# A change to a kernel

A Trainium2 kernel in Tile. Each change is traced through the code before it is run; then its result is given, and at the end why.

## The inputs

From the reference program:

~~~python
kernel_name = 'mk_adaln_d1_jaxref_r4_bb4f68'
~~~

The reference program's inputs, by name, type and shape:

~~~text
L0_attn_x: float32 [8, 2048, 256]
L0_attn_Wq: float32 [256, 1024]
L0_attn_Wk: float32 [256, 1024]
L0_attn_Wv: float32 [256, 1024]
L0_attn_Wo: float32 [1024, 256]
L0_attn_Wa: float32 [256, 16]
L0_attn_ba: float32 [16]
L0_ffn_gate_W: float32 [256, 8]
L0_ffn_gate_b: float32 [8]
L0_ffn_expert_W: float32 [8, 256, 256]
L0_ffn_expert_b: float32 [8, 256]
L0_c: float32 [8, 256]
L0_wmod: float32 [256, 1536]
~~~

## The kernel

This version passes the check below. Parts that the changes do not touch are left out, as marked.

~~~python
from contextlib import ExitStack
import concourse.bass as bass
import concourse.tile as tile
from concourse import mybir
from concourse.masks import make_identity
from concourse._compat import with_exitstack
F32 = mybir.dt.float32
AF = mybir.ActivationFunctionType
ALU = mybir.AluOpType
AX = mybir.AxisListType
P = 128
C = 128
G = 2
GT = G * C
DH = 64
LN_EPS = 1e-5
ATTN_EPS = 1e-6
DECAY_SHIFT = 2.0
# ... lines 19 to 24 stand in the diff
    tc: tile.TileContext,
    x: bass.AP,
    wq: bass.AP,
    wk: bass.AP,
    wv: bass.AP,
    wo: bass.AP,
    wa: bass.AP,
    ba: bass.AP,
    gate_w: bass.AP,
    gate_b: bass.AP,
    expert_w: bass.AP,
    expert_b: bass.AP,
    c: bass.AP,
    wmod: bass.AP,
    out: bass.AP,
):
    nc = tc.nc
    B, N, D = x.shape
    F = wq.shape[1]
    H = F // DH
    NP = H // 2
# ... lines 46 to 51 stand in the diff
    def mm_tile(name):
        return psum.tile([P, 512], F32, tag="mm", name=name, bufs=3)
    def sm_tile(name):
        return psum.tile([P, 4, C], F32, tag="sm", name=name, bufs=2)
    def sc_tile(name):
        return psum.tile([P, 4, C], F32, tag="sc", name=name, bufs=3)
    nc.scalar.preload_act_table_set("natural_log_exp_and_others")
    ident = cpool.tile([P, P], F32, tag="ident", name="ident")
    make_identity(nc, ident)
    ones = cpool.tile([P, P], F32, tag="ones", name="ones")
    nc.gpsimd.memset(ones, 1.0)
    sel = cpool.tile([P, 2, 32], F32, tag="sel", name="sel")
    nc.gpsimd.memset(sel, 0.0)
    for u in range(2):
        for q in range(2):
            nc.gpsimd.memset(sel[q * DH : (q + 1) * DH, u, 2 * q + u : 2 * q + u + 1], 1.0)
# ... lines 68 to 79 stand in the diff
        return t
    silu = cpool.tile([B, D], F32, tag="silu", name="silu")
    nc.vector.tensor_scalar(silu, c_sb, -80.0, None, ALU.max)
    nc.scalar.activation(silu, silu, AF.Exp, scale=-1.0)
    nc.vector.tensor_scalar(silu, silu, 1.0, None, ALU.add)
    nc.vector.reciprocal(silu, silu)
    nc.vector.tensor_mul(silu, silu, c_sb)
    pt = mm_tile("pt_silu")
    for k in range(KD):
        nc.tensor.transpose(pt[:, k * B : (k + 1) * B], silu[:, k * P : (k + 1) * P], ident[:B, :B])
    siluT = cpool.tile([P, KD, B], F32, tag="siluT", name="siluT")
    nc.vector.tensor_copy(siluT.rearrange("p k b -> p (k b)"), pt[:, : KD * B])
    modT = {}
    with tc.tile_pool(name="early", bufs=1) as early:
        wmod_sb = early.tile([P, KD, 4, D], F32, tag="wmod_sb", name="wmod_sb")
        for n in range(2):
            for k in range(KD):
# ... lines 97 to 102 stand in the diff
            modT[which] = t
            for half in range(KD):
                col = (n * KD + half) * B
                for k in range(KD):
                    nc.tensor.matmul(
                        pm[:, col : col + B],
                        wmod_sb[:, k, n, half * P : (half + 1) * P],
                        siluT[:, k, :],
                        start=(k == 0),
                        stop=(k == KD - 1),
                    )
            nc.vector.tensor_scalar(
                t.rearrange("p k b -> p (k b)"),
                pm[:, n * KD * B : (n + 1) * KD * B],
                float(n % 2),
# ... lines 118 to 123 stand in the diff
        nc.sync.dma_start(
            out=xt, in_=x[b, g * GT : (g + 1) * GT, :].rearrange("(c p) d -> p c d", p=P)
        )
        return xt
    wa_raw = weights(wa, H, "wa_raw", nc.scalar)
    wa_sb = cpool.tile([P, KD, 32], F32, tag="wa_sb", name="wa_sb")
    nc.gpsimd.memset(wa_sb, 0.0)
    bias_a = cpool.tile([G * 32, 1], F32, tag="bias_a", name="bias_a")
    nc.gpsimd.memset(bias_a, 0.0)
    for k in range(KD):
# ... lines 134 to 137 left out
    for r in range(2 * G):
        row = (r // 2) * 32 + (r % 2) * NP
        nc.sync.dma_start(
            out=bias_a[row : row + NP, :],
            in_=ba.rearrange("(j q o) -> q j o", q=2, o=1)[r % 2],
        )
    wq_sb = weights(wq, F, "wq_sb", nc.sync)
    wk_sb = weights(wk, F, "wk_sb", nc.scalar)
    wv_sb = weights(wv, F, "wv_sb", nc.sync)
    wo_sb = cpool.tile([P, NP, D], F32, tag="wo_sb", name="wo_sb")
# ... lines 148 to 153 left out
                    :, :, u, :
                ],
                in_=wo_v[u, q],
            )
# ... lines 158 to 193 stand in the diff
        for i, xt in enumerate(sides):
            for ch in range(G):
                st = wk2.tile([P, 6], F32, tag="st", name=f"st_{tag}_{i}_{ch}", bufs=4)
                nc.vector.bn_stats(st, xt[:, ch, :])
                nc.vector.bn_aggr(mv[:, i * G + ch, :], st)
        v = wk2.tile([P, 2 * G], F32, tag="lnv", name=f"lnv_{tag}")
        y = wk2.tile([P, 2 * G], F32, tag="lny", name=f"lny_{tag}")
        n = k * G
        nc.vector.tensor_scalar(v[:, :n], mv[:, :n, 1], LN_EPS, None, ALU.add)
        nc.scalar.activation(y[:, :n], v[:, :n], AF.Ln)
        nc.scalar.activation(y[:, :n], y[:, :n], AF.Exp, scale=-0.5)
        return sides, mv, v, y, n
    def norm_rows(stats, tag):
        sides, mv, v, y, n = stats
        t = wk2.tile([P, 2 * G], F32, tag="lnt", name=f"lnt_{tag}")
        nc.vector.tensor_mul(t[:, :n], v[:, :n], y[:, :n])
        nc.vector.tensor_mul(t[:, :n], t[:, :n], y[:, :n])
        nc.vector.tensor_scalar(t[:, :n], t[:, :n], -0.5, 1.5, ALU.mult, ALU.add)
        nc.vector.tensor_mul(y[:, :n], y[:, :n], t[:, :n])
        rows = []
# ... lines 214 to 220 stand in the diff
                )
                rows[-1].append(r)
        return rows
    def modulated(rows, b, shift, scale, tag):
        pn = mm_tile(f"pn_{tag}")
        for ch in range(G):
            for half in range(KD):
                nc.tensor.transpose(
                    pn[:, half * GT + ch * C : half * GT + (ch + 1) * C],
                    rows[ch][:, half * P : (half + 1) * P],
                    ident,
                )
        hT = wk2.tile([P, KD, GT], F32, tag=f"hT{shift}", name=f"hT_{tag}")
        for half in range(KD):
            nc.scalar.activation(
                hT[:, half, :],
                pn[:, half * GT : (half + 1) * GT],
                AF.Identity,
                bias=modT[shift][:, half, b : b + 1],
                scale=modT[scale][:, half, b : b + 1],
            )
        return hT
    def project(hT, nm, tag):
# ... lines 244 to 246 left out
        for jj in range(0, NP, 2):
# ... lines 248 to 257 left out
            low = wk2.tile([P, 2 * GT], F32, tag="low", name=f"low{nm}_{tag}_{jj}", bufs=2)
# ... lines 259 to 264 left out
    def decays(hT, tag):
# ... lines 266 to 279 left out
        nc.scalar.activation(e, e, AF.Exp, scale=-1.0)
        nc.scalar.activation(e, e, AF.Ln, bias=1.0)
        nc.vector.tensor_sub(e, e, y)
        le = wk2.tile([R2, 2, C], F32, tag="le", name=f"le_{tag}", bufs=2)
        nc.vector.tensor_tensor_scan(le[:, 0, :], ones[:R2, :C], e, 0.0, ALU.mult, ALU.add)
        nc.scalar.activation(le[:, 1, :], le[:, 0, :], AF.Exp, scale=-1.0)
        led = dram.tile([2, R2, C], F32, tag="led", name=f"led_{tag}")
        nc.sync.dma_start(out=led.rearrange("n r t -> r n t"), in_=le)
        left = wk2.tile([R2, C], F32, tag="left", name=f"left_{tag}", bufs=1)
# ... lines 289 to 291 left out
        nc.scalar.activation(a, e, AF.Exp, scale=-1.0)
        ad = dram.tile([H, G, C], F32, tag="ad", name=f"ad_{tag}")
        for ch in range(G):
            nc.sync.dma_start(out=ad[:, ch, :], in_=a[ch * 32 : ch * 32 + H, :])
        return le, left, led, ad
    def by_token(le, left, tag):
        pc = mm_tile(f"pc_{tag}")
        nc.tensor.transpose(pc[:, :R2], le[:, 0, :], ident[:R2, :R2])
        nc.tensor.transpose(pc[:, R2 : 2 * R2], left, ident[:R2, :R2])
        lt = wk2.tile([P, 2, G, 32], F32, tag="lt", name=f"lt_{tag}")
        nc.vector.tensor_copy(lt.rearrange("p n c r -> p (n c r)"), pc[:, : 2 * R2])
        return lt
    def spread_pairs(dst, src):
        for q in range(2):
            nc.sync.dma_start(
                out=dst[q * DH : (q + 1) * DH],
                in_=src[q * NP : (q + 1) * NP].partition_broadcast(DH),
            )
    def chunk_decays(led, lt, ch, tag):
        dec = wk2.tile([P, H, C], F32, tag="dec", name=f"dec_{tag}", bufs=2)
        nc.sync.dma_start(out=dec, in_=led[0, ch * 32 : ch * 32 + H, :].partition_broadcast(P))
        el = wk2.tile([P, NP, C], F32, tag="el", name=f"el_{tag}", bufs=2)
        spread_pairs(el, led[1, ch * 32 : ch * 32 + H, :])
        yield dec, el
        nc.gpsimd.affine_select(
            out=dec, in_=dec, compare_op=ALU.is_ge, fill=1e30, base=0,
            pattern=[[0, H], [1, C]], channel_multiplier=-1,
        )
        for h in range(H):
            nc.scalar.activation(
                dec[:, h, :], dec[:, h, :], AF.Exp, scale=-1.0, bias=lt[:, 0, ch, h : h + 1]
            )
            if h % 4 == 3:
                yield
# ... lines 326 to 332 stand in the diff
            nc.vector.tensor_tensor_scan(
                zz[:, j, :],
                at[:, j, :],
                kT[:, j, :],
                0.0 if z is None else z[:, j : j + 1],
                ALU.mult,
                ALU.add,
            )
            if j % 2:
                nc.vector.tensor_copy(z_new[:, j - 1 : j + 1], zz[:, j - 1 : j + 1, GT - 1])
                yield
    def denominators(qT, zz, tag):
        pd = mm_tile(f"pd_{tag}")
        for u in range(2):
            for g in range(4):
                nc.tensor.matmul(
                    pd[g * 32 : (g + 1) * 32, :GT],
# ... lines 350 to 360 left out
        for ch in range(G):
            rb = wk2.tile([P, NP, C], F32, tag="rb", name=f"rb_{tag}_{ch}", bufs=2)
# ... lines 363 to 375 left out
    class Chunk:
        def __init__(self, cur, ch, S, last, gt, tag):
            self.xt, self.hT, self.qT, self.kT, self.lt = (
                cur.xt, cur.hT, cur.qT, cur.kT, cur.lt
            )
            self.dec, self.el = cur.dec_el[ch]
            self.whole, self.rb = cur.whole[ch], cur.rb[ch]
            self.ch, self.S, self.last, self.gt, self.tag = ch, S, last, gt, tag
            self.tok = slice(ch * C, (ch + 1) * C)
            self.oT = wk2.tile([P, NP, C], F32, tag="oT", name=f"oT_{tag}", bufs=1)
        def scores(self, half):
            sc = [sc_tile(f"sc_{self.tag}_{half}_{q}") for q in range(2)]
            for i in range(4):
                for q in range(2):
                    rows = slice(q * DH, (q + 1) * DH)
                    nc.tensor.matmul(
                        sc[q][:, i, :],
                        self.kT[rows, half * 4 + i, self.tok],
                        self.qT[rows, half * 4 + i, self.tok],
                        start=True,
                        stop=True,
                    )
            for q in range(2):
                w4 = self.dec[:, q * NP + half * 4 : q * NP + half * 4 + 4, :]
                nc.vector.tensor_mul(w4, sc[q], w4)
        def keys(self):
            if self.last:
                return
            self.kd = wk2.tile([P, H, DH], F32, tag="kd", name=f"kd_{self.tag}", bufs=1)
            for i in range(2):
                pk = mm_tile(f"pk_{self.tag}_{i}")
                for j in range(4):
                    nc.tensor.transpose(
                        pk[:, j * P : (j + 1) * P], self.kT[:, i * 4 + j, self.tok], ident
                    )
                nc.vector.tensor_mul(
                    self.kd[:, i * 8 : (i + 1) * 8, :].rearrange("p (j q) d -> p j q d", q=2),
                    pk.rearrange("p (j q d) -> p j q d", q=2, d=DH),
                    self.lt[:, 1, self.ch, :H]
                    .rearrange("p (q j) -> p j q", q=2)[:, i * 4 : i * 4 + 4, :]
                    .unsqueeze(3)
                    .to_broadcast([P, 4, 2, DH]),
# ... lines 418 to 424 stand in the diff
                    pv,
                    self.hT[:, k, self.tok],
                    wv_sb[:, k, i * 512 : (i + 1) * 512],
                    start=(k == 0),
                    stop=(k == KD - 1),
                )
            nc.scalar.copy(self.v[:, i * 512 : (i + 1) * 512], pv)
        def from_state(self):
            self.po = [sm_tile(f"po_{self.tag}_{u}") for u in range(2)]
            if self.S is None:
                return
            for i in range(NP // 2):
                for u in range(2):
                    for q in range(2):
                        rows = slice(q * DH, (q + 1) * DH)
                        to = slice((q ^ u) * DH, ((q ^ u) + 1) * DH)
                        nc.tensor.matmul(
                            self.po[u][to, i, :],
                            self.S[rows, 2 * i + u, :],
                            self.el[rows, 2 * i + u, :],
                            start=(i == 0),
                            stop=False,
                            skip_group_check=True,
                        )
        def outputs(self, u):
            po = self.po[u]
            for i in range(NP // 2):
                for half in range(2):
                    j = 2 * i + u
                    q = half ^ u
                    h = 2 * j + q
                    nc.tensor.matmul(
                        po[half * DH : (half + 1) * DH, i, :],
                        self.v[:, h * DH : (h + 1) * DH],
                        self.dec[:, q * NP + j, :],
                        start=(self.S is None and i == 0),
                        stop=True,
                        skip_group_check=True,
                    )
            def pairs(t):
                return t.rearrange("p (g u) t -> p g u t", u=2)[:, :, u, :]
            nc.vector.tensor_mul(pairs(self.oT), po, pairs(self.rb))
        def state(self):
            if self.last:
                return None
            S_new = wk2.tile([P, NP, DH], F32, tag="S", name=f"S_{self.tag}")
# ... lines 471 to 487 left out
            if self.S is None:
# ... lines 489 to 492 left out
        def project(self):
            pw = mm_tile(f"pw_{self.tag}")
            for j in range(NP):
                nc.tensor.matmul(
                    pw[:, :D], self.oT[:, j, :], wo_sb[:, j, :], start=(j == 0), stop=(j == NP - 1)
                )
# ... lines 499 to 522 stand in the diff
            gateb_sb.unsqueeze(1).to_broadcast([P, G, E]),
        )
        nc.vector.tensor_scalar(p, p, SCORE_MIN, None, ALU.max)
# ... lines 526 to 602 stand in the diff
            self.tag = f"{self.b}_{self.g}"
            self.xt = load_x(self.b, self.g)
            self.dec_el, self.whole, self.rb = [None] * G, [None] * G, [None] * G
            self.last = self.g == NG - 1
    def advance(gen, k=1):
        for _ in range(k):
            if gen is not None:
                next(gen, None)
    def decayed_queries(x, ch):
        if x.g == 0 and ch == 0:
            return
        el = x.dec_el[ch][1]
        x.whole[ch] = wk2.tile([P, NP], F32, tag="whole", name=f"whole_{x.tag}_{ch}", bufs=3)
# ... lines 616 to 738 stand in the diff
    "L0_c", "L0_wmod",
]
_OUTS = [((8, 2048, 256), "float32")]
def kernel(**inputs):
# ... lines 743 to 749 left out
    for name in _INS:
        a = _np.ascontiguousarray(inputs[name])
        arrays[f"in_{name}_dram"] = a
        args.append(
            nc.dram_tensor(
# ... lines 755 to 757 left out
    for i, (shape, dtype) in enumerate(_OUTS):
        dt = _mybir.dt.from_np(_np.dtype(dtype))
        args.append(nc.dram_tensor(f"out_{i}_dram", shape, dt, kind="ExternalOutput").ap())
# ... lines 761 to 764 left out
~~~

## The check

Each version is built for the chip and then run in the instruction-level simulator with its race detector on. The run must end, and the outputs must be finite and agree with the reference within bounds. A version can fail by a data race, a semaphore race, a deadlock, NaN or inf, wrong values, a read of memory that it has not written, or a refusal by the build. The simulator fills memory that was never written with NaN and refuses most reads of bytes that still belong to an earlier tile. Tile gives a tile its slot at its first write; tiles of one tag take their slots in the order in which the code first writes them, while other ready work may be reordered; a deadlock over slots is found when the kernel is built. The race detector takes semaphore waits and drains, with what follows from them, as order. Queue order serves between TensorE's matmuls and transposes, except in the row-tile case below; on another engine it does not order a compute instruction's write after an earlier compute instruction's read, whatever the distance. It also counts as data races, when nothing orders them, two engines on one PSUM bank and 32-partition quadrant, reads included; two matmuls from different row tiles of one tiling mode into one bank and quadrant; and two Pool instructions in which different Q7 cores both read or both write the same 16 partitions, the cores being counted from each operand's start partition. A wait on an engine's compute instruction covers its earlier compute instructions. Most reads of SBUF or PSUM bytes last written under another tensor's name are refused, padding included.

## Change 1, to the kernel above

~~~diff
--- before.py
+++ after.py
@@ -19,6 +19,7 @@
 W_MIN = 0.1
 SCORE_MIN = 1e-4
 TOP_K = 2
+I32 = mybir.dt.int32
 @with_exitstack
 def adaln_block_kernel(
     ctx: ExitStack,
@@ -46,6 +47,11 @@
     KD = D // P
     E = gate_w.shape[1]
     NG = N // GT
+    UNITS = [(b, 0, NG) for b in range(B - 1)] + [(B - 1, 0, NG - 3), (B - 1, NG - 3, NG)]
+    def tiles_of(unit):
+        return (TOP_K * GT * (unit[2] - unit[1]) + E * (P - 1)) // P
+    MAX_TILES = max(tiles_of(u) for u in UNITS)
+    ROWS = E * N + E * P
     cpool = ctx.enter_context(tc.tile_pool(name="cpool", bufs=1))
     psum = ctx.enter_context(tc.tile_pool(name="psum", bufs=2, space=bass.MemoryType.PSUM))
     dram = ctx.enter_context(tc.tile_pool(name="dram", bufs=3, space=bass.MemoryType.DRAM))
@@ -68,12 +74,22 @@
     firsts = cpool.tile([P, G, E], F32, tag="firsts", name="firsts")
     for e in range(E):
         nc.vector.memset(firsts[:, :, e : e + 1], float(E - e))
+    before = cpool.tile([P, P], F32, tag="before", name="before")
+    nc.gpsimd.memset(before, 1.0)
+    nc.gpsimd.affine_select(
+        out=before, in_=before, compare_op=ALU.is_gt, fill=0.0, base=0,
+        pattern=[[1, P]], channel_multiplier=-1,
+    )
+    first_row = cpool.tile([P, E], F32, tag="first_row", name="first_row")
+    for e in range(E):
+        nc.vector.memset(first_row[:, e : e + 1], float(e * N))
+    count_int = cpool.tile([P, MAX_TILES], I32, tag="count_int", name="count_int")
+    nc.gpsimd.iota(count_int, pattern=[[1, MAX_TILES]], base=0, channel_multiplier=0)
+    count = cpool.tile([P, MAX_TILES], F32, tag="count", name="count")
+    nc.vector.tensor_copy(count, count_int)
     c_sb = cpool.tile([B, D], F32, tag="c_sb", name="c_sb")
     nc.sync.dma_start(out=c_sb, in_=c)
-    wgate_sb = cpool.tile([P, KD, 2, D], F32, tag="wgate_sb", name="wgate_sb")
     wmod_v = wmod.rearrange("(k p) (n s d) -> p k n s d", p=P, n=2, d=D)
-    for k in range(KD):
-        nc.scalar.dma_start(out=wgate_sb[:, k], in_=wmod_v[:, k, :, 2, :])
     def weights(ap, cols, name, eng):
         t = cpool.tile([P, ap.shape[0] // P, cols], F32, tag=name, name=name)
         eng.dma_start(out=t, in_=ap.rearrange("(k p) f -> p k f", p=P))
@@ -97,6 +113,9 @@
                 nc.scalar.dma_start(
                     out=wmod_sb[:, k, 2 * n : 2 * n + 2, :], in_=wmod_v[:, k, n, 0:2, :]
                 )
+        wgate_sb = early.tile([P, KD, 2, D], F32, tag="wgate_sb", name="wgate_sb")
+        for k in range(KD):
+            nc.scalar.dma_start(out=wgate_sb[:, k], in_=wmod_v[:, k, :, 2, :])
         pm = mm_tile("pm_mod")
         for n, which in enumerate((0, 1, 3, 4)):
             t = cpool.tile([P, KD, B], F32, tag=f"modT{which}", name=f"modT{which}")
@@ -118,6 +137,24 @@
                 None,
                 ALU.add,
             )
+        pg = mm_tile("pg")
+        for k in range(KD):
+            nc.tensor.matmul(
+                pg[:B],
+                siluT[:, k, :],
+                wgate_sb[:, k].rearrange("p n d -> p (n d)"),
+                start=(k == 0),
+                stop=(k == KD - 1),
+            )
+        sign = early.tile([B, 2 * D], F32, tag="sign", name="sign")
+        nc.vector.tensor_scalar(sign, pg[:B], 0.0, 2.0, ALU.is_ge, ALU.mult)
+        ab = early.tile([B, 2 * D], F32, tag="ab", name="ab")
+        nc.scalar.activation(ab, pg[:B], AF.Abs)
+        nc.vector.tensor_scalar(ab, ab, 0.25, None, ALU.max)
+        nc.vector.scalar_tensor_tensor(ab, sign, 1.0, ab, ALU.subtract, ALU.mult)
+        nc.vector.tensor_scalar(ab[:, D:], ab[:, D:], 1.0 / TOP_K, None, ALU.mult)
+        gates_d = dram.tile([B, 2 * D], F32, tag="gates_d", name="gates_d", bufs=1)
+        nc.sync.dma_start(out=gates_d, in_=ab)
     wk2 = ctx.enter_context(tc.tile_pool(name="wk2", bufs=2))
     def load_x(b, g):
         xt = wk2.tile([P, G, D], F32, tag="xt", name=f"xt_{b}_{g}", bufs=4)
@@ -158,36 +195,18 @@
     gate_sb = weights(gate_w, E, "gate_sb", nc.scalar)
     gateb_sb = cpool.tile([P, E], F32, tag="gateb_sb", name="gateb_sb")
     nc.sync.dma_start(out=gateb_sb, in_=gate_b.partition_broadcast(P))
-    ew_sb = cpool.tile([P, KD, E, D], F32, tag="ew_sb", name="ew_sb")
+    ew_d = dram.tile([E, P, KD + 1, D], F32, tag="ew_d", name="ew_d", bufs=1)
     for k in range(KD):
-        (nc.sync, nc.scalar)[k % 2].dma_start(
-            out=ew_sb[:, k], in_=expert_w[:, k * P : (k + 1) * P, :].rearrange("e p f -> p e f")
-        )
-    eb_sb = cpool.tile([E, D], F32, tag="eb_sb", name="eb_sb")
-    nc.sync.dma_start(out=eb_sb, in_=expert_b)
+        nc.scalar.dma_start(out=ew_d[:, :, k, :], in_=expert_w[:, k * P : (k + 1) * P, :])
+    for e in range(E):
+        nc.scalar.dma_start(out=ew_d[e, :, KD, :], in_=expert_b[e].partition_broadcast(P))
     nc.vector.tensor_scalar(bias_a, bias_a, DECAY_SHIFT, None, ALU.add)
     def gates(b):
-        col = wk2.tile([P, KD, P], F32, tag="gcol", name=f"gcol_{b}", bufs=1)
-        nc.gpsimd.tensor_copy(col, siluT[:, :, b : b + 1].to_broadcast([P, KD, P]))
-        pg = mm_tile(f"pg_{b}")
-        for n in range(2):
-            for k in range(KD):
-                nc.tensor.matmul(
-                    pg[:, n * D : (n + 1) * D],
-                    col[:, k, :],
-                    wgate_sb[:, k, n, :],
-                    start=(k == 0),
-                    stop=(k == KD - 1),
-                )
-        sign = wk2.tile([P, 2 * D], F32, tag="low", name=f"gsign_{b}")
-        nc.vector.tensor_scalar(sign, pg, 0.0, 2.0, ALU.is_ge, ALU.mult)
-        ab = wk2.tile([P, 2 * D], F32, tag="low", name=f"gabs_{b}")
-        nc.scalar.activation(ab, pg, AF.Abs)
-        nc.vector.tensor_scalar(ab, ab, 0.25, None, ALU.max)
-        gt = wk2.tile([P, 2 * D], F32, tag="gt", name=f"gt_{b}", bufs=2)
-        nc.vector.scalar_tensor_tensor(gt, sign, 1.0, ab, ALU.subtract, ALU.mult)
-        nc.vector.tensor_scalar(gt[:, D:], gt[:, D:], 1.0 / TOP_K, None, ALU.mult)
-        return gt.rearrange("p (n d) -> p n d", n=2)
+        gt = wk2.tile([P, 2, D], F32, tag="gt", name=f"gt_{b}", bufs=4)
+        nc.sync.dma_start(
+            out=gt.rearrange("p n d -> p (n d)"), in_=gates_d[b].partition_broadcast(P)
+        )
+        return gt
     def norm_stats(sides, tag):
         k = len(sides)
         mv = wk2.tile([P, 2 * G, 2], F32, tag="mv", name=f"mv_{tag}")
@@ -214,7 +233,7 @@
         for i, xt in enumerate(sides):
             rows.append([])
             for ch in range(G):
-                r = wk2.tile([P, D], F32, tag="lnn", name=f"lnn_{tag}_{i}_{ch}", bufs=4)
+                r = wk2.tile([P, D], F32, tag="lnn", name=f"lnn_{tag}_{i}_{ch}", bufs=6)
                 at = i * G + ch
                 nc.vector.tensor_scalar(
                     r, xt[:, ch, :], mv[:, at, 0:1], y[:, at : at + 1], ALU.subtract, ALU.mult
@@ -326,7 +345,7 @@
     def key_sums(kT, ad, z, tag):
         at = wk2.tile([P, NP, GT], F32, tag="at", name=f"at_{tag}", bufs=1)
         spread_pairs(at, ad.rearrange("h c t -> h (c t)"))
-        zz = wk2.tile([P, NP, GT], F32, tag="zz", name=f"zz_{tag}", bufs=1)
+        zz = at
         z_new = wk2.tile([P, NP], F32, tag="z", name=f"z_{tag}")
         yield zz, z_new
         for j in range(NP):
@@ -418,7 +437,7 @@
                 )
         def values(self, i):
             if i == 0:
-                self.v = wk2.tile([P, F], F32, tag="v", name=f"v_{self.tag}")
+                self.v = wk2.tile([P, F], F32, tag="v", name=f"v_{self.tag}", bufs=1)
             pv = mm_tile(f"pv_{self.tag}_{i}")
             for k in range(KD):
                 nc.tensor.matmul(
@@ -499,24 +518,24 @@
             dx = wk2.tile([P, D], F32, tag="dx", name=f"dx_{self.tag}", bufs=1)
             nc.vector.tensor_mul(dx, pw[:, :D], self.gt[:, 0, :])
             nc.gpsimd.tensor_add(self.xt[:, self.ch, :], self.xt[:, self.ch, :], dx)
-    def routing(h2T, tag):
+    def routing(x, unit):
+        tag = x.tag
         pg = mm_tile(f"pgate_{tag}")
         for ch in range(G):
             for k in range(KD):
                 nc.tensor.matmul(
                     pg[:, ch * E : (ch + 1) * E],
-                    h2T[:, k, ch * C : (ch + 1) * C],
+                    x.h2T[:, k, ch * C : (ch + 1) * C],
                     gate_sb[:, k, :],
                     start=(k == 0),
                     stop=(k == KD - 1),
                 )
         def small(nm, cols=E):
             return wk2.tile([P, G, cols], F32, tag=f"r{nm}", name=f"r{nm}_{tag}")
-        def wide(ap):
-            return ap.to_broadcast([P, G, E])
-        p, col, mark, taken, picked = (
-            small("p"), small("col", 1), small("mark"), small("taken"), small("picked"),
-        )
+        def wide(ap, cols=E):
+            return ap.to_broadcast([P, G, cols])
+        p, col, mark, top = small("p"), small("col", 1), small("mark"), small("top", TOP_K)
+        picks = wk2.tile([P, G, TOP_K, E], F32, tag="rpicks", name=f"rpicks_{tag}")
         nc.vector.tensor_add(
             p,
             pg[:, : G * E].rearrange("p (c e) -> p c e", c=G),
@@ -526,77 +545,201 @@
         nc.vector.tensor_reduce(col, p, AX.X, ALU.max)
         nc.vector.tensor_sub(p, p, wide(col))
         nc.scalar.activation(p, p, AF.Exp)
-        comb = small("comb")
-        yield comb
+        yield
         nc.vector.tensor_reduce(col, p, AX.X, ALU.add)
         nc.vector.reciprocal(col, col)
         nc.vector.tensor_mul(p, p, wide(col))
         for n in range(TOP_K):
             left = p if n == 0 else mark
+            best = top[:, :, n : n + 1]
             if n:
-                nc.vector.scalar_tensor_tensor(mark, picked, -2.0, p, ALU.mult, ALU.add)
-            nc.vector.tensor_reduce(col, left, AX.X, ALU.max)
-            nc.vector.tensor_tensor(mark, left, wide(col), ALU.is_equal)
+                nc.vector.scalar_tensor_tensor(
+                    mark, picks[:, :, 0, :], -2.0, p, ALU.mult, ALU.add
+                )
+            nc.vector.tensor_reduce(best, left, AX.X, ALU.max)
+            nc.vector.tensor_tensor(mark, left, wide(best), ALU.is_equal)
             nc.vector.tensor_mul(mark, mark, firsts)
             nc.vector.tensor_reduce(col, mark, AX.X, ALU.max)
-            one = picked if n == 0 else taken
-            nc.vector.tensor_tensor(one, mark, wide(col), ALU.is_equal)
-            if n:
-                nc.vector.tensor_add(picked, picked, taken)
+            nc.vector.tensor_tensor(picks[:, :, n, :], mark, wide(col), ALU.is_equal)
             yield
-        nc.vector.scalar_tensor_tensor(comb, p, W_MIN, picked, ALU.max, ALU.mult)
-        nc.vector.tensor_reduce(col, comb, AX.X, ALU.add)
+        both = small("both")
+        nc.gpsimd.tensor_add(both, picks[:, :, 0, :], picks[:, :, 1, :])
+        hist = wk2.tile([P, G + 1, E], F32, tag="hist", name=f"hist_{tag}")
+        if unit.hist is None:
+            nc.gpsimd.memset(hist[:, 0, :], 0.0)
+        else:
+            nc.gpsimd.tensor_copy(hist[:, 0, :], unit.hist[:, G, :])
+        for ch in range(G):
+            nc.gpsimd.tensor_add(hist[:, ch + 1, :], hist[:, ch, :], both[:, ch, :])
+        unit.hist = hist
+        nc.vector.tensor_scalar(top, top, W_MIN, None, ALU.max)
+        nc.vector.tensor_reduce(col, top, AX.X, ALU.add)
         nc.vector.reciprocal(col, col)
-        nc.vector.tensor_mul(comb, comb, wide(col))
+        here = slice((x.g - unit.first) * G, (x.g - unit.first + 1) * G)
+        nc.vector.tensor_mul(unit.weights[:, here, :], top, wide(col, TOP_K))
         yield
-    def experts(xt, h2T, comb, gt, b, g, tag):
-        acc = wk2.tile([P, G, D], F32, tag="acc", name=f"acc_{tag}")
-        pt = mm_tile(f"pct_{tag}")
-        for ch in range(G):
-            nc.tensor.transpose(pt[:E, ch * C : (ch + 1) * C], comb[:, ch, :], ident)
-        combT = wk2.tile([E, GT], F32, tag="combT", name=f"combT_{tag}")
-        nc.vector.tensor_copy(combT, pt[:E, :GT])
-        yield
-        pb = mm_tile(f"pb_{tag}")
-        for ch in range(G):
-            nc.tensor.matmul(
-                pb[:, ch * D : (ch + 1) * D],
-                combT[:, ch * C : (ch + 1) * C],
-                eb_sb,
-                start=True,
-                stop=True,
-            )
-        nc.scalar.copy(acc.rearrange("p c d -> p (c d)"), pb)
+        pr = mm_tile(f"prank_{tag}")
+        nc.tensor.matmul(
+            pr[:, : G * E], before, both.rearrange("p c e -> p (c e)"), start=True, stop=False
+        )
+        nc.tensor.matmul(
+            pr[:, : G * E],
+            ones,
+            hist[:, :G, :].rearrange("p c e -> p (c e)"),
+            start=False,
+            stop=True,
+        )
+        nc.vector.tensor_add(
+            mark,
+            pr[:, : G * E].rearrange("p (c e) -> p c e", c=G),
+            first_row.unsqueeze(1).to_broadcast([P, G, E]),
+        )
+        nc.vector.tensor_mul(picks, picks, mark.unsqueeze(2).to_broadcast([P, G, TOP_K, E]))
+        nc.vector.tensor_reduce(top, picks, AX.X, ALU.add)
+        nc.vector.tensor_copy(unit.rows[:, here, :], top)
         yield
         for ch in range(G):
-            for ee in range(0, E, 2):
-                pz = mm_tile(f"pz_{tag}_{ch}_{ee}")
-                for k in range(KD):
-                    nc.tensor.matmul(
-                        pz,
-                        h2T[:, k, ch * C : (ch + 1) * C],
-                        ew_sb[:, k, ee : ee + 2, :].rearrange("p e f -> p (e f)"),
-                        start=(k == 0),
-                        stop=(k == KD - 1),
+            for n in range(TOP_K):
+                at = (x.g - unit.first) * G + ch
+                nc.gpsimd.indirect_dma_start(
+                    out=unit.xrows[:, :],
+                    out_offset=bass.IndirectOffsetOnAxis(
+                        ap=unit.rows[:, at, n : n + 1], axis=0
+                    ),
+                    in_=x.rows[ch],
+                    in_offset=None,
+                )
+        yield
+    class Unit:
+        def __init__(self, n):
+            self.n = n
+            self.b, self.first, self.end = UNITS[n]
+            self.groups = self.end - self.first
+            self.tiles = tiles_of(UNITS[n])
+            self.hist = None
+            self.rows = wk2.tile([P, NG * G, TOP_K], I32, tag="rows", name=f"rows_{n}", bufs=4)
+            self.weights = wk2.tile(
+                [P, NG * G, TOP_K], F32, tag="weights", name=f"weights_{n}", bufs=4
+            )
+            self.xrows = dram.tile([ROWS, D], F32, tag="xrows", name=f"xrows_{n}", bufs=3)
+            self.yrows = dram.tile([ROWS, D], F32, tag="yrows", name=f"yrows_{n}", bufs=4)
+            self.xd = dram.tile([N, D], F32, tag="xd", name=f"xd_{n}", bufs=4)
+        def plan(self):
+            n, T = self.n, self.tiles
+            pl = mm_tile(f"plen_{n}")
+            nc.tensor.matmul(pl[:, :E], ones, self.hist[:, G, :], start=True, stop=True)
+            MT = N // P
+            steps = wk2.tile([P, E, MT], F32, tag="psteps", name=f"psteps_{n}", bufs=1)
+            nc.vector.scalar_tensor_tensor(
+                steps,
+                count[:, :MT].unsqueeze(1).to_broadcast([P, E, MT]),
+                float(P),
+                pl[:, :E].unsqueeze(2).to_broadcast([P, E, MT]),
+                ALU.mult,
+                ALU.is_lt,
+            )
+            num = wk2.tile([P, E], F32, tag="pnum", name=f"pnum_{n}", bufs=1)
+            nc.vector.tensor_reduce(num, steps, AX.X, ALU.add)
+            ends = wk2.tile([P, E], F32, tag="pends", name=f"pends_{n}", bufs=1)
+            nc.vector.tensor_tensor_scan(ends, ones[:, :E], num, 0.0, ALU.mult, ALU.add)
+            past = wk2.tile([P, T, E], F32, tag="ppast", name=f"ppast_{n}", bufs=1)
+            nc.vector.tensor_tensor(
+                past,
+                count[:, :T].unsqueeze(2).to_broadcast([P, T, E]),
+                ends.unsqueeze(1).to_broadcast([P, T, E]),
+                ALU.is_ge,
+            )
+            exp = wk2.tile([P, T], F32, tag="pexp", name=f"pexp_{n}", bufs=1)
+            nc.vector.tensor_reduce(exp, past, AX.X, ALU.add)
+            nc.vector.tensor_mul(past, past, num.unsqueeze(1).to_broadcast([P, T, E]))
+            row = wk2.tile([P, T], F32, tag="prow", name=f"prow_{n}", bufs=1)
+            nc.vector.tensor_reduce(row, past, AX.X, ALU.add)
+            nc.vector.tensor_sub(row, count[:, :T], row)
+            nc.vector.tensor_scalar(row, row, float(P), None, ALU.mult)
+            nc.vector.scalar_tensor_tensor(row, exp, float(N), row, ALU.mult, ALU.add)
+            nc.vector.tensor_scalar(exp, exp, float(E - 1), None, ALU.min)
+            self.table = wk2.tile([P, 2, T], I32, tag="ptable", name=f"ptable_{n}")
+            nc.vector.tensor_copy(self.table[:, 0, :], row)
+            nc.vector.tensor_copy(self.table[:, 1, :], exp)
+    class ExpertTile:
+        def __init__(self, unit, i):
+            self.unit, self.i, self.tag = unit, i, f"{unit.n}_{i}"
+        def load(self):
+            u = self.unit
+            self.row = nc.sync.value_load(
+                u.table[0:1, 0, self.i : self.i + 1], min_val=0, max_val=ROWS - P
+            )
+            e = nc.sync.value_load(u.table[0:1, 1, self.i : self.i + 1], min_val=0, max_val=E - 1)
+            self.x = wk2.tile([P, D], F32, tag="xg", name=f"xg_{self.tag}", bufs=4)
+            nc.sync.dma_start(out=self.x, in_=u.xrows[bass.ds(self.row, P), :])
+            self.w = wk2.tile([P, KD + 1, D], F32, tag="we", name=f"we_{self.tag}", bufs=3)
+            nc.sync.dma_start(
+                out=self.w, in_=ew_d[bass.ds(e, 1)].rearrange("o p k f -> (o p) k f")
+            )
+        def turn(self):
+            b = self.unit.b
+            pt = mm_tile(f"pxt_{self.tag}")
+            for k in range(KD):
+                nc.tensor.transpose(
+                    pt[:, k * P : (k + 1) * P], self.x[:, k * P : (k + 1) * P], ident
+                )
+            self.xT = wk2.tile([P, KD, P], F32, tag="xgT", name=f"xgT_{self.tag}")
+            for k in range(KD):
+                nc.scalar.activation(
+                    self.xT[:, k, :],
+                    pt[:, k * P : (k + 1) * P],
+                    AF.Identity,
+                    bias=modT[3][:, k, b : b + 1],
+                    scale=modT[4][:, k, b : b + 1],
+                )
+        def apply(self):
+            py = mm_tile(f"py_{self.tag}")
+            for k in range(KD):
+                nc.tensor.matmul(
+                    py[:, :D], self.xT[:, k, :], self.w[:, k, :], start=(k == 0), stop=(k == KD - 1)
+                )
+            y = wk2.tile([P, D], F32, tag="yg", name=f"yg_{self.tag}")
+            nc.vector.tensor_add(y, py[:, :D], self.w[:, KD, :])
+            nc.sync.dma_start(out=self.unit.yrows[bass.ds(self.row, P), :], in_=y)
+    class Combine:
+        def __init__(self, unit, g):
+            self.unit, self.g, self.tag = unit, g, f"{unit.n}_{g}"
+        def load(self):
+            u = self.unit
+            self.x = wk2.tile([P, G, D], F32, tag="xc", name=f"xc_{self.tag}", bufs=1)
+            nc.sync.dma_start(
+                out=self.x,
+                in_=u.xd[self.g * GT : (self.g + 1) * GT, :].rearrange("(c p) d -> p c d", p=P),
+            )
+            self.y = {}
+            for ch in range(G):
+                at = (self.g - u.first) * G + ch
+                for n in range(TOP_K):
+                    y = wk2.tile([P, D], F32, tag="yc", name=f"yc_{self.tag}_{ch}_{n}", bufs=4)
+                    nc.gpsimd.indirect_dma_start(
+                        out=y,
+                        out_offset=None,
+                        in_=u.yrows[:, :],
+                        in_offset=bass.IndirectOffsetOnAxis(ap=u.rows[:, at, n : n + 1], axis=0),
                     )
-                for e in range(2):
-                    nc.vector.scalar_tensor_tensor(
-                        acc[:, ch, :],
-                        pz[:, e * D : (e + 1) * D],
-                        comb[:, ch, ee + e : ee + e + 1],
-                        acc[:, ch, :],
-                        ALU.mult,
-                        ALU.add,
-                    )
-                if ee + 2 == E:
-                    nc.gpsimd.tensor_mul(acc[:, ch, :], acc[:, ch, :], gt[:, 1, :])
-                    nc.gpsimd.tensor_add(xt[:, ch, :], xt[:, ch, :], acc[:, ch, :])
-                if ee + 2 == E and ch == G - 1:
-                    nc.sync.dma_start(
-                        out=out[b, g * GT : (g + 1) * GT, :].rearrange("(c p) d -> p c d", p=P),
-                        in_=xt,
-                    )
-                yield
+                    self.y[ch, n] = y
+        def finish(self):
+            u = self.unit
+            gt = gates_of[u.b]
+            for ch in range(G):
+                at = (self.g - u.first) * G + ch
+                a, c = self.y[ch, 0], self.y[ch, 1]
+                nc.vector.tensor_scalar(a, a, u.weights[:, at, 0:1], None, ALU.mult)
+                nc.vector.scalar_tensor_tensor(
+                    a, c, u.weights[:, at, 1:2], a, ALU.mult, ALU.add
+                )
+                nc.gpsimd.tensor_mul(a, a, gt[:, 1, :])
+                nc.gpsimd.tensor_add(self.x[:, ch, :], self.x[:, ch, :], a)
+            g = self.g
+            nc.sync.dma_start(
+                out=out[u.b, g * GT : (g + 1) * GT, :].rearrange("(c p) d -> p c d", p=P),
+                in_=self.x,
+            )
     class Group:
         def __init__(self, n):
             self.b, self.g = divmod(n, NG)
@@ -616,123 +759,193 @@
         nc.gpsimd.tensor_copy(x.whole[ch], el[:, :, C - 1])
         nc.gpsimd.tensor_mul(el, el, x.qT[:, :, ch * C : (ch + 1) * C])
     total = B * NG
+    gates_of = {0: gates(0)}
     live = {0: Group(0)}
-    live[0].gt = gates(0)
+    units = [None] * len(UNITS)
+    unit_of = {}
+    for n, (b, first, end) in enumerate(UNITS):
+        for g in range(first, end):
+            unit_of[b * NG + g] = n
     rows = norm_rows(norm_stats([live[0].xt], "first"), "first")
     S = z = None
+    queue, loaded, turned = [], [], []
+    waiting, fetched = [], []
+    left = {}
+    def load_tile():
+        if queue:
+            t = queue.pop(0)
+            t.load()
+            loaded.append(t)
+    def expert_tiles(k=1):
+        for _ in range(k):
+            if loaded and not turned:
+                t = loaded.pop(0)
+                t.turn()
+                turned.append(t)
+            load_tile()
+            if turned:
+                now = turned.pop(0)
+                if loaded:
+                    t = loaded.pop(0)
+                    t.turn()
+                    turned.append(t)
+                now.apply()
+                left[now.unit.n] -= 1
+                if left[now.unit.n] == 0:
+                    u = now.unit
+                    waiting.extend(Combine(u, g) for g in range(u.first, u.end))
+    def fetch_outputs():
+        if waiting:
+            o = waiting.pop(0)
+            o.load()
+            fetched.append(o)
+    def finish_outputs():
+        while fetched:
+            fetched.pop(0).finish()
     with tc.manual_schedule():
         for n in range(-1, total + 1):
             here, ahead, prev = live.get(n), live.get(n + 1), live.pop(n - 1, None)
             if n + 2 < total:
                 live[n + 2] = Group(n + 2)
-            kp = qp = dk = zk = ex = rt = None
+            kp = qp = dk = zk = rt = None
             c0 = c1 = None
+            slots = -(-len(queue) // max(1, 8 - (n - 1) % 8)) if n < 57 else 9
+            slots = min(slots, 9)
+            share = [slots * (i + 1) // 6 - slots * i // 6 for i in range(6)]
             if here:
                 if here.g == 0:
                     S = None
-                c0 = Chunk(here, 0, S, False, here.gt, f"{here.tag}_0")
+                c0 = Chunk(here, 0, S, False, gates_of[here.b], f"{here.tag}_0")
                 c0.scores(0)
                 c0.keys()
             if ahead:
                 ahead.hT = modulated(rows[0], ahead.b, 0, 1, f"a{ahead.tag}")
             if here:
                 c0.scores(1)
-            if prev:
-                prev.h2T = modulated(rows[-1], prev.b, 3, 4, f"f{prev.tag}")
-            if here:
                 c0.values(0)
                 c0.values(1)
             if ahead:
-                le, left, led, ad = decays(ahead.hT, ahead.tag)
-            if prev:
-                rt = routing(prev.h2T, prev.tag)
-                comb = next(rt)
-            if ahead:
+                le, left_, led, ad = decays(ahead.hT, ahead.tag)
                 kp = project(ahead.hT, "k", ahead.tag)
                 ahead.kT = next(kp)
                 zk = key_sums(ahead.kT, ad, None if ahead.g == 0 else z, ahead.tag)
                 zz, z = next(zk)
-            advance(kp)
+            if prev:
+                prev.rows = rows[-1]
+                prev.h2T = modulated(prev.rows, prev.b, 3, 4, f"f{prev.tag}")
+                u = unit_of[n - 1]
+                if units[u] is None:
+                    units[u] = Unit(u)
+                unit = units[u]
+                rt = routing(prev, unit)
+            fetch_outputs()
+            advance(kp, 2)
+            expert_tiles(share[0])
+            advance(rt)
             if here:
                 c0.from_state()
                 c0.outputs(0)
-            advance(rt)
-            if here:
                 c0.outputs(1)
                 S = c0.state()
             advance(rt)
             advance(kp)
             if ahead:
-                ahead.lt = by_token(le, left, ahead.tag)
+                ahead.lt = by_token(le, left_, ahead.tag)
                 dk = chunk_decays(led, ahead.lt, 0, f"{ahead.tag}_0")
                 ahead.dec_el[0] = next(dk)
             advance(rt)
+            advance(kp)
+            expert_tiles(share[1])
             if here:
                 c0.project()
-            advance(kp, 2)
-            if prev:
-                ex = experts(prev.xt, prev.h2T, comb, prev.gt, prev.b, prev.g, prev.tag)
-            if here:
-                c1 = Chunk(here, 1, S, here.last, here.gt, f"{here.tag}_1")
-                c1.scores(0)
-                c1.keys()
-            advance(ex)
-            advance(dk)
-            if here:
-                c1.scores(1)
-            advance(ex)
-            if here:
-                c1.values(0)
-            advance(zk)
-            if here:
-                c1.values(1)
-            advance(dk)
-            advance(zk)
+            advance(rt)
+            finish_outputs()
             if ahead:
                 qp = project(ahead.hT, "q", ahead.tag)
                 ahead.qT = next(qp)
-            for jj in range(4):
-                advance(qp)
-                advance(dk, jj % 2)
-                if jj >= 2:
-                    advance(zk)
-                if ahead:
+            advance(qp)
+            advance(dk)
+            advance(rt)
+            advance(qp)
+            advance(dk)
+            expert_tiles(share[2])
+            if here:
+                c1 = Chunk(here, 1, S, here.last, gates_of[here.b], f"{here.tag}_1")
+                c1.scores(0)
+                c1.keys()
+            advance(zk)
+            if prev and n - 1 == unit.b * NG + unit.end - 1:
+                unit.plan()
+            if here:
+                c1.scores(1)
+            advance(zk)
+            advance(dk)
+            if here:
+                c1.values(0)
+                c1.values(1)
+            advance(dk)
+            advance(qp)
+            advance(zk)
+            advance(qp)
+            advance(zk)
+            if ahead:
+                for jj in range(4):
                     nc.gpsimd.tensor_mul(
                         zz[:, 2 * jj : 2 * jj + 2, :],
                         zz[:, 2 * jj : 2 * jj + 2, :],
                         ahead.qT[:, 2 * jj : 2 * jj + 2, :],
                     )
-                if here and jj == 1:
-                    c1.from_state()
-                    c1.outputs(0)
-                    c1.outputs(1)
-                    S = c1.state()
+            advance(rt)
+            expert_tiles(share[3])
+            if here:
+                c1.from_state()
+                c1.outputs(0)
+                c1.outputs(1)
+                S = c1.state()
             if ahead:
                 decayed_queries(ahead, 0)
                 dk = chunk_decays(led, ahead.lt, 1, f"{ahead.tag}_1")
                 ahead.dec_el[1] = next(dk)
+            expert_tiles(share[4])
+            if ahead:
+                ahead.rb = denominators(ahead.qT, zz, ahead.tag)
             if here:
                 c1.project()
-            advance(ex, 2)
-            if n + 2 < total and n + 2 > 0:
-                far = live[n + 2]
-                far.gt = gates(far.b) if far.g == 0 else live[n + 1].gt
+                u = unit_of[n]
+                if units[u] is None:
+                    units[u] = Unit(u)
+                nc.sync.dma_start(
+                    out=units[u].xd[here.g * GT : (here.g + 1) * GT, :].rearrange(
+                        "(c p) d -> p c d", p=P
+                    ),
+                    in_=here.xt,
+                )
+            if n + 2 < total and (n + 2) % NG == 0 and n > 0:
+                gates_of[(n + 2) // NG] = gates((n + 2) // NG)
             after = [live[n + 2].xt] if n + 2 < total else []
             if here:
                 after.append(here.xt)
             if after:
                 stats = norm_stats(after, f"s{n}")
-            advance(ex, 2)
-            if ahead:
-                ahead.rb = denominators(ahead.qT, zz, ahead.tag)
-                advance(dk)
-            for part in range(4):
-                if after and part == 2:
-                    rows = norm_rows(stats, f"{n}")
-                advance(ex)
-                advance(dk)
+            advance(dk, 2)
+            expert_tiles(share[5])
+            if after:
+                rows = norm_rows(stats, f"{n}")
+            advance(dk, 2)
             if ahead:
                 decayed_queries(ahead, 1)
+            if prev and n - 1 == unit.b * NG + unit.end - 1:
+                queue.extend(ExpertTile(unit, i) for i in range(unit.tiles))
+                left[unit.n] = unit.tiles
+                load_tile()
+                load_tile()
+        while queue or loaded or turned:
+            expert_tiles()
+            fetch_outputs()
+            finish_outputs()
+        while waiting:
+            fetch_outputs()
+            finish_outputs()
 _INS = [
     "L0_attn_x", "L0_attn_Wq", "L0_attn_Wk", "L0_attn_Wv", "L0_attn_Wo", "L0_attn_Wa",
     "L0_attn_ba", "L0_ffn_gate_W", "L0_ffn_gate_b", "L0_ffn_expert_W", "L0_ffn_expert_b",
~~~

### Trace

1. The hunks in order.
 - Constants: I32, UNITS, `tiles_of`, `MAX_TILES`, `ROWS = E * N + E * P`.
 - cpool: `before`, `first_row`, `count_int`, `count` added; `wgate_sb` moves to pool `early`.
 - Gates: computed once for all B rows in PSUM tile `pg`, stored to DRAM `gates_d`; `gt` becomes a broadcast load, bufs 4.
 - Expert weights: `ew_sb`/`eb_sb` become DRAM `ew_d`, bias as block KD.
 - `lnn` bufs 4 to 6; `zz = at`; tag `v` gets bufs=1.
 - `routing`: histogram, ranks, row numbers, indirect scatter into `unit.xrows`.
 - New classes `Unit`, `ExpertTile`, `Combine`: DRAM tags `xrows` (3), `yrows` (4), `xd` (4); SBUF tags `xg`, `we`, `xgT`, `yg`, `xc`, `yc`, `rows`, `weights` and the plan tags.
 - Main loop re-ordered, with a tail that drains the queues.

2. Shapes: `_OUTS` gives B=8, N=2048, D=256, so KD=2, GT=256, NG=8. UNITS has 7 full batches plus (7,0,5) and (7,5,8): 9 units. Total is 64 groups.

3. Gates. `pg[:B]` is 8 partitions by 2*D=512 fp32, exactly one 2 KiB bank. Both matmuls write the same range, with start at k=0. `sign` and `ab` each take a single PSUM input. `ab` is fully written before `in_=ab` reaches `gates_d`, and `gates(b)` reads a row of that. All bytes have a writer under their own name.

4. Is `wgate_sb` read after `early` closes? Its only reader is the `pg` matmul loop inside the `with`; `gates` no longer uses it. The old per-batch use is removed, so this closes.

5. `zz = at`: the scan writes `zz[:, j, :]` while reading `at[:, j, :]`, same addresses and same step. The carry-out `z_new` is copied at odd j, before the `nc.gpsimd.tensor_mul` on `zz`, which follows the fourth `advance(zk)`. NP=8 gives four yields and four advances are printed, so the multiply sees finished sums.

6. Routing yields: after Exp, after pick 0, after pick 1, after the weights, after the ranks, after the scatter. Six `advance(rt)` calls are printed per trip: after share[0], after `c0.state()`, after `dec_el[0]`, after `c0.project()`, after the qp/dk pair, and before share[3]. The sixth emits the scatter. `unit.plan()` comes between the fifth and sixth, and needs only `unit.hist`, set in the fourth. No read precedes its writer.

7. Ranks: `before` keeps 1 where i > p, so its matmul counts earlier tokens of the chunk. `ones` with `hist[:, :G, :]` adds all earlier chunks. Only the first matmul has start=True and the second covers the same columns, so it accumulates. `first_row` adds e*2048. `picks` is one-hot, so `top` is an exact integer below 2^24, cast into `unit.rows`. Thus expert e with c_e tokens has rows e*2048 to e*2048+c_e-1 written, and no others.

8. `plan`: `num` counts m with 128*m < c_e, that is ceil(c_e/128). `ends` is its running sum. For tile i, `row = (i - tiles before)*128 + exp*2048`. Past the last used tile exp=E, so row = E*2048 + (i-total)*128. T is (4096 + 127E)//128 for a full unit, at most 31+E for positive E of this size, and total is at least 32. The last row offset is therefore below E*128 - 128, inside `max_val=ROWS - P`. Bounds close.

9. Who writes the rows that `ExpertTile.load` reads with `in_=u.xrows[bass.ds(self.row, P), :]`? Each trip takes 128 whole rows. The only writer of `xrows` is the indirect scatter: 2 rows per token, 4096 for a full unit. No memset and no other DMA touches `u.xrows`. All T tiles go into the queue (`for i in range(unit.tiles)`). With E=8, T=5112//128=39, so 39*128=4992 distinct rows are read and 4096 are written: 896 rows were never written. For any E of 2 or more, T is at least 33, so at least 128 surplus rows are read whatever the routing. If counts are not multiples of 128, part lies in the last tile of an expert, and the rest in the spare rows at E*2048 onwards.

10. Could those rows be skipped or masked? `load` has no condition, and `min` on `exp` only clamps the weight index. `turn` transposes all 128 rows and `nc.scalar.activation` reads every column of `pt`; `apply` multiplies them. Nothing bounds the row count. In unit 0 the tile is fresh DRAM, so the surplus rows are the simulator's NaN fill. They reach `xg`, then TensorE and ScalarE.

11. Do they spoil the outputs? Each padding token is a column of `xT`, hence a row of `py`, and lands in a `yrows` row that `Combine.load` never gathers, since it uses `u.rows`. If the transpose moves values untouched, outputs stay finite; the read itself is still of unwritten bytes.

12. `xrows` has bufs=3, and unit 3 scatters into `xrows_3`. Unit 3's padding covers rows that its own scatter did not write. Reading them as `xrows_3` is a read of unwritten rows too.

13. Remaining places. Unit 3 first scatters around n=25, while unit 0's tiles are drained over n=9 to 16. `lnn` with 6 slots holds at most four new rows beside two older. `yc` has 4 slots and `finish_outputs` drains each load before the next fetch. `xd`'s unit 4 writes at n=32, after unit 0's combines around n=17 to 25. PSUM stays 3+2+3=8 banks. GpSimd operands (`both`, `hist`, `a`) are all SBUF. The full SBUF sum cannot be formed, as lines are left out.

14. Weighing: no certain deadlock or illegal operand is printed. The read of unwritten `xrows` rows is certain on every schedule and independent of data, first met in unit 0's tiles after n=8. Whether it is reported at the load or as NaN at the first compute is the uncertainty; the cause is a read of memory never written. The forecast is that failure, with some chance that ungathered padding is tolerated.

Verdict before the run: it reads memory that it has not written, or goes out of bounds (chance of passing: 21 in 100).

### Result

The version deadlocked.

~~~text
DeadlockException: Deadlock detected!
Tile we_2_0_16632 (needed by I-16633, InstDMACopy from kernel.py::676) is waiting for a slot of tag 'we' of pool 'wk2' (bufs=3); all of that tag's slots are held by we_1_36_16248, we_1_37_16469, we_1_38_16574.
Tile pk_3_1_1_0_17050 (needed by I-17051, InstMatmult from kernel.py::427) is waiting for a slot of tag 'mm' of pool 'psum' (bufs=3); all of that tag's slots are held by pq_3_2_2_16989, pxt_1_37_17024, py_1_36_17030.
If the tiles on a line above must be live at the same time, raise bufs= for their tag or give some of them another tag.
  line 974, in kernel: with _tile.TileContext(nc) as tc:
~~~

## Trying a fix

The first line has `we_2_0` waiting while tiles 36, 37 and 38 of unit 1 hold all three `we` slots. `expert_tiles` leaves two tiles in hand and loads a third, which fits. But the two unconditional `load_tile()` calls, added at each unit's end, raise the two to four after unit 0 and to six after unit 1. At the end of n=24, `we_2_0` thus needs the apply of tile 36, which comes in `share[2]` of n=25. The SyncE queue stops there, before the `dec` load of n=25, whose Exp stands on ScalarE ahead of that apply. The mm line shows the stalled work: `pq_3_2_2`, `pxt_1_37`, `py_1_36`. The priming must top up to two tiles in hand, which needs no more SBUF, whereas a larger `bufs` would be outgrown by later units.

~~~diff
--- before.py
+++ after.py
@@ -938,6 +938,6 @@
                 queue.extend(ExpertTile(unit, i) for i in range(unit.tiles))
                 left[unit.n] = unit.tiles
-                load_tile()
-                load_tile()
+                while len(loaded) + len(turned) < 2:
+                    load_tile()
         while queue or loaded or turned:
             expert_tiles()
~~~

With two tiles in hand, the third load waits only for a tile applied in an earlier call, so `we` no longer holds the SyncE queue on later work. The queue starts at 39 instead of 37; 35 loads in seven trips and 4 in the eighth still empty it. The main risk is the fault of steps 9 to 12, which the deadlock hid: padding rows of `xrows` are read without a writer. That risk outweighs any doubt about the slots. Chance of passing: 42 in 100.

The patched version produced NaN or inf.

~~~text
NonfiniteError: xrows_0_868 has 10240 nan elements, 31.25%
~~~

### A second try, on top of the first

The first fault is gone: the build ends, and the run reaches the fault that it hid. A row load covers 128*256 = 32768 elements; 10240 of them are 40 whole rows. This is the fault of steps 9 to 11: a load through `u.xrows[bass.ds(self.row, P), :]` takes 128 rows, while the scatter wrote only one row per pick, here 88 of them. Step 12's padding rows in `xrows_3` are the same slip. The counts are data, so the patch has every row of each unit's own `xrows` written before its first scatter. Filling in `Unit.__init__` does so, and Tile orders the scatters after it. Padding results are never gathered, so any finite value serves; a row block of `wo_sb` needs no SBUF. `yrows` is gathered only at rows that `apply` wrote.

~~~diff
--- before.py
+++ after.py
@@ -623,4 +623,8 @@
             )
             self.xrows = dram.tile([ROWS, D], F32, tag="xrows", name=f"xrows_{n}", bufs=3)
+            nc.sync.dma_start(
+                out=self.xrows.rearrange("(r p) d -> p r d", p=P),
+                in_=wo_sb[:, 0, :].unsqueeze(1).to_broadcast([P, ROWS // P, D]),
+            )
             self.yrows = dram.tile([ROWS, D], F32, tag="yrows", name=f"yrows_{n}", bufs=4)
             self.xd = dram.tile([N, D], F32, tag="xd", name=f"xd_{n}", bufs=4)
~~~

With E=8, `ROWS` is 17408, or 136 blocks of 128 rows, so one DMA names every row once, spare rows included. It comes before the unit's first scatter. About 1088 data descriptors per DMA engine stay far below 65,535. What remains is whether the repeated source builds, whether the gather from `yrows` is checked only at its gathered rows, and values never yet compared. Chance of passing: 73 in 100.

The patched version passed the check.

The run confirms both repairs together: the build ends, and the run meets no nonfinite rows, stale reads or wrong values (not run on a chip). The first try puts an `Exp` on ScalarE ahead of the apply of tile 36, but the printed `apply` has no ScalarE instruction. What holds its matmuls or its VectorE add behind that `Exp` is not printed; the left-out lines of `project` are the likely place. The hand-over patch cures the deadlock and gives up the two priming loads where two tiles are already in hand. The fill cures the unwritten read for the check, but writes 17408 rows per unit where a full unit had at most 896 unwritten rows to read, and its scatters wait for it. No output gathers a padding row, so what the fill mends is the read that the check refuses, not a value of the output. "The queue starts at 39 instead of 37" is false of unit 0, which still starts at 37.

## Why change 1 failed

Two rules decide. From the code and the build: under `tc.manual_schedule()` a load issued before the apply that frees its slot holds its queue, and the build deadlocks if that apply needs work that stands behind the load. Leaving a slot free at each handover avoids this. Before the change no expert tile was loaded; `ew_sb` was resident. From the check: a 128-row load must find every row written, gathered later or not.

On a chip. The build stops while the instructions are being ordered, so no program exists and nothing reaches a chip.

The trace in hindsight. Step 13 went wrong: it looked at `lnn`, `yc`, `xd` and `xrows`, but no step counted `we` against its three slots. It took unit 0's tiles as "drained over n=9 to 16"; by `share` and `expert_tiles`, 0_37 and 0_38 are applied in n=17, so unit 0's combines load in n=18 to 25, not from 17. Step 14's "no certain deadlock" rested on that gap. The first handover survives because `we_1_1` waits only for 0_37, applied at `share[1]`, before the first `Exp` on `dec` of that trip.

Steps 9 to 11 found the second fault, which the first try's run then met at a row load of unit 0, before any compute on the rows: that settles step 14's doubt about where it is reported. Step 12's read was never reached, and the patched version removes it. A deadlock found at build should have been ranked ahead of any simulated read.

To carry over. When a prefetch queue carries tiles over from one unit to the next, count loaded but unapplied tiles across the handover against the tag's `bufs`, over at least two handovers. Then check what stands behind the waiting load on its issuing queue. Where a load takes a fixed block of rows, check that the padding rows have a writer too.
